# A change to a kernel

A Trainium2 kernel in raw Bass. Each change is traced through the code before it is run; then its result is given, and at the end why.

## The inputs

The reference program's inputs, by name, type and shape:

~~~text
L0_attn_x: float32 [2, 4096, 256]
L0_attn_time_mix_k: float32 [256]
L0_attn_time_mix_v: float32 [256]
L0_attn_time_mix_r: float32 [256]
L0_attn_W_k: float32 [256, 256]
L0_attn_W_v: float32 [256, 256]
L0_attn_W_r: float32 [256, 256]
L0_attn_W_o: float32 [256, 256]
L0_attn_time_decay: float32 [256]
L0_attn_time_first: float32 [256]
L0_ffn_w1_w: float32 [1024, 256]
L0_ffn_w1_s: float32 [1024]
L0_ffn_w2_w: float32 [1024, 256]
L0_ffn_w2_s: float32 [1024]
L0_ffn_h1_w: float32 [1024, 1024]
L0_ffn_h1_s: float32 [1024]
L0_ffn_h2_w: float32 [1024, 1024]
L0_ffn_h2_s: float32 [1024]
L0_ffn_w3_w: float32 [256, 1024]
L0_ffn_w3_s: float32 [256]
~~~

## The kernel

This version passes the check below. Parts that the changes do not touch are left out, as marked.

~~~python
import itertools
from contextlib import ExitStack
import numpy as np
from concourse import mybir
F32 = mybir.dt.float32
F32R = mybir.dt.float32r
BF16 = mybir.dt.bfloat16
U16 = mybir.dt.uint16
I32 = mybir.dt.int32
ALU = mybir.AluOpType
ACT = mybir.ActivationFunctionType
AX_X = mybir.AxisListType.X
P = 128
# ... lines 14 to 23 left out
class Tally:
    def __init__(self, ctx, nc, name, per, unit=1, ahead=1, like=None):
        self.sem = like.sem if like else ctx.enter_context(nc.semaphore(name))
# ... lines 27 to 29 left out
    def at(self, tile, k=None):
        k = self.per if k is None else k
        return tile * (self.per * self.unit) + (self.ahead * self.per + k) * self.unit
# ... lines 33 to 35 left out
class Chain:
    def __init__(self, ctx, nc, name, per=0):
        self.sem = ctx.enter_context(nc.semaphore(name))
        self.per, self.n = per, 0
    def link(self, instruction):
        instruction.then_inc(self.sem, 1)
        self.n += 1
# ... lines 43 to 48 left out
    def __init__(self, ctx, nc, chunks, seqs, halves, seg, banks, tok, dve_chain, pool_chain, ahead, seqs_ahead, like=None):
        n_seqs, blocks = len(seqs), len(seqs) * halves
        self.seqs = slice(seqs[0], seqs[-1] + 1)
        self.pairs = seqs
        self.blocks = range(seqs[0] * halves, (seqs[-1] + 1) * halves)
        self.cols = slice(seqs[0] * seg, (seqs[-1] + 1) * seg)
        self.banks, self.tok = banks, tok
# ... lines 56 to 61 left out
        self.pe_kvr = by_chunk("pe_kvr", 3 * chunks, like and like.pe_kvr)
        self.pe_wo = by_seq("pe_wo", n_seqs, like and like.pe_wo)
        self.pe_x2T = by_chunk("pe_x2T", chunks, like and like.pe_x2T)
        self.act_x = by_chunk("act_x", 2 + chunks, like and like.act_x)
        self.act_kvr = by_chunk("act_kvr", 3 * chunks, like and like.act_kvr)
        self.act_exp = by_chunk("act_exp", 5, like and like.act_exp)
        self.act_x2 = by_chunk("act_x2", chunks, like and like.act_x2)
        self.act_seed = by_seq("act_seed", n_seqs, like and like.act_seed)
        self.act_x1 = by_seq("act_x1", n_seqs, like and like.act_x1)
        self.act_norm1 = by_seq("act_norm1", blocks, like and like.act_norm1)
        self.act_norm2 = by_seq("act_norm2", blocks, like and like.act_norm2)
        self.dve_mix = by_chunk("dve_mix", 3 * chunks, like and like.dve_mix)
# ... lines 74 to 79 left out
def build(nc, x, vectors, w_mix, w_ffn, s3, out):
    n_seq, T, D = x.shape
    DC = D // P
    H = 1024
    HC = H // P
    TILE = 512
    SEG = TILE // n_seq
    HALVES = SEG // P
    NB = TILE // P
    NT = T // SEG
# ... lines 90 to 92 left out
    HALF = Q // 2
    QC = HC // 2
    STEPS, SLOTS = 7, 7
    HALF_STEPS = 2 * 2 * STEPS
# ... lines 97 to 100 left out
    out_tiles = out.rearrange("n (i h p) d -> n i p h d", h=HALVES, p=P)
    with ExitStack() as ctx:
        def sb(name, shape, dt=F32):
            return ctx.enter_context(nc.sbuf_tensor(name, shape, dt))
        def overlay(name, shape, dt):
            with nc.sbuf_tensor(name, shape, dt) as t:
# ... lines 107 to 112 left out
        DONE = (2, 4, 6, 17, 23)
# ... lines 114 to 119 left out
        seq = sb("seq", [P, DC, n_seq, SEG + 1])
# ... lines 121 to 127 left out
        v_sb = sb("v_sb", [P, DC, TILE])
        x1_next = sb("x1_next", [P, NB, D])
# ... lines 130 to 140 left out
        s3_row = sb("s3_row", [P, D])
        ident = sb("ident", [P, P])
        carry_x = sb("carry_x", [P, DC, n_seq, 1])
        carry_p = sb("carry_p", [P, DC, n_seq, 1])
# ... lines 145 to 160 left out
        acc0, acc1, acc2 = (ctx.enter_context(nc.psum_tensor(f"acc{i}", [P, 1024], F32)) for i in range(3))
        att = ctx.enter_context(nc.psum_tensor("att", [P, 1024], F32))
        BANK = [t[:, 512 * h:512 * (h + 1)] for t in (acc0, acc1, acc2, att) for h in range(2)]
        PAIRS = [(BANK[a], BANK[a + 1]) for a in (0, 4, 6, 2, 0, 4, 2, 4)]
        REUSE = {4: 1, 5: 2, 6: 4, 7: 6}
        KVR_BANK = [2, 3, 0, 1, 2, 3]
        X = [acc0, acc2]
        Y = [acc2, acc0]
        Z = acc1
        B11, T1, B21, B22, T2, T3, T4, B12 = range(8)
# ... lines 171 to 177 stand in the diff
        PLAIN_BANKS = [((acc2, att), (acc0, acc1)), ((acc2, acc0), (acc2, acc0))]
        GATE_BANKS = [[BANK[b] for b in order] for order in ((4, 5, 6, 7, 2, 3, 1, 6), (0, 1, 4, 5, 2, 3, 4, 5))]
# ... lines 180 to 185 stand in the diff
        def flat(slot):
            return slot.rearrange("p c o -> p (c o)").bitcast(F32)
        scratch = nc.dram_tensor("scratch", [2, STEPS + 1, 2, P, HALF], F32, kind="Internal").ap()
        w_plain = nc.dram_tensor("w_plain", [P, W3], F32, kind="Internal").ap()
        tmk, tmv, tmr, decay, first = (vec[:, DC * j:DC * (j + 1)] for j in range(5))
        s1, s2, sh1, sh2 = (vec[:, 5 * DC + HC * j:5 * DC + HC * (j + 1)] for j in range(4))
        norm_ch = norm[:].rearrange("p (c t) -> p c t", c=DC)
        out_tok = mix_v[:].rearrange("p c t -> p (c t)").rearrange("p (b d) -> p b d", b=NB)
# ... lines 194 to 197 left out
        now, before = seq[:, :, :, 1:], seq[:, :, :, 0:SEG]
# ... lines 199 to 205 left out
        ld_const = ctx.enter_context(nc.semaphore("ld_const"))
        ld_first = [ctx.enter_context(nc.semaphore(f"ld_first{n}")) for n in range(n_seq)]
        ld_w, through_w3, ld_s3 = (ctx.enter_context(nc.semaphore(n)) for n in ("ld_w", "through_w3", "ld_s3"))
        ld_raw = [[ctx.enter_context(nc.semaphore(f"ld_raw{l + 1}_{k}")) for k in range(4)] for l in range(2)]
        ld_eighth = [ctx.enter_context(nc.semaphore(f"ld_eighth{l + 1}")) for l in range(2)]
        sums = [ctx.enter_context(nc.semaphore(f"sums{l + 1}")) for l in range(2)]
        st_block = [[ctx.enter_context(nc.semaphore(f"st_block{l + 1}_{k}")) for k in range(4)] for l in range(2)]
        st_sum = [[ctx.enter_context(nc.semaphore(f"st_sum{l + 1}_{k}")) for k in range(4)] for l in range(2)]
        setup_pool = ctx.enter_context(nc.semaphore("setup_pool"))
        setup_dve = ctx.enter_context(nc.semaphore("setup_dve"))
        setup_ident = ctx.enter_context(nc.semaphore("setup_ident"))
        spare = ctx.enter_context(nc.semaphore("spare"))
        flag_sum = ctx.enter_context(nc.semaphore("flag_sum"))
        flag_set = ctx.enter_context(nc.semaphore("flag_set"))
        low_done = ctx.enter_context(nc.semaphore("low_done"))
        ld_stage = ctx.enter_context(nc.semaphore("ld_stage"))
# ... lines 222 to 230 left out
        FIRST = [Mixing(ctx, nc, DC, range(1), HALVES, SEG, FIRST_BANKS[0], by_block(norm_first), *first_chains, ahead=0, seqs_ahead=0)]
        FIRST.append(Mixing(ctx, nc, DC, range(1, 2), HALVES, SEG, FIRST_BANKS[1], by_block(norm_first), *first_chains, ahead=1, seqs_ahead=1,
                            like=FIRST[0]))
        WHOLE = Mixing(ctx, nc, DC, range(n_seq), HALVES, SEG, [BANK[b] for b in (6, 7, 6, 7)], by_block(norm[:]),
                       Chain(ctx, nc, "dve_chain", 40), Chain(ctx, nc, "pool_chain", 28), ahead=1, seqs_ahead=0, like=FIRST[0])
        pe_a, pe_b, pe_half, pe_w3 = (tally(n, k) for n, k in (("pe_a", HC), ("pe_b", HC), ("pe_half", HALF_STEPS), ("pe_w3", 2)))
# ... lines 237 to 242 left out
        act_g11, act_g12, act_g22, act_g21 = (tally(n, 2 * QC) for n in ("act_g11", "act_g12", "act_g22", "act_g21"))
# ... lines 244 to 246 left out
        dve_loB11, dve_loT1, dve_loT23, dve_loB22, dve_loB21, dve_loT4 = (tally(f"dve_lo{n}", 1) for n in (
            "B11", "T1", "T23", "B22", "B21", "T4"))
        act_hiG11, act_hiG12, act_hiG22, act_hiG21 = (tally(f"act_hiG{n}", 1) for n in (11, 12, 22, 21))
        dve_loG11, dve_loG12, dve_loG22, dve_loG21 = (tally(f"dve_loG{n}", 1) for n in (11, 12, 22, 21))
        dve_fin = tally("dve_fin", 2)
        dve_seed, pool_rstd = tally("dve_seed", 2), tally("pool_rstd", 2)
        ld_ring = [tally(f"ld_ring{k}", USES, 16) for k in range(SLOTS)]
        ld_x = tally("ld_x", n_seq, 16)
# ... lines 255 to 261 stand in the diff
        first_y = ctx.enter_context(nc.semaphore("first_y"))
        first_moments = ctx.enter_context(nc.semaphore("first_moments"))
        first_seed = ctx.enter_context(nc.semaphore("first_seed"))
        first_rstd = ctx.enter_context(nc.semaphore("first_rstd"))
# ... lines 266 to 271 left out
        def _(sp):
# ... lines 273 to 281 left out
            def keep_x1(t, parts=None):
                sp.wait_ge(WHOLE.act_x1.sem, WHOLE.act_x1.at(t))
                stand_alone(sp, spare, t)
                for n in range(n_seq):
                    st_x1.add(sp.dma_start(out_tiles[n, t], x1_next[:, HALVES * n:HALVES * (n + 1), :]))
            def stored(i):
                sp.wait_ge(st_out.sem, st_out.at(i))
# ... lines 289 to 297 stand in the diff
                    src = AREA[block][:, HALF * (n % 2):HALF * (n % 2 + 1)]
                    sp.wait_ge(ld_raw[0][block], 16)
                else:
                    src = scratch[1, PLAIN_WEIGHTS[n // 2], n % 2]
                    sp.wait_ge(st_block[1][n // 2], 16)
                if n < SLOTS:
# ... lines 304 to 313 stand in the diff
                    if l == 0:
                        load_plain(1, n)
                    else:
                        sp.sem_inc(ld_ring[n].sem, (USES - 2) * 16)
                        load_ring(n)
            def to_scratch(l, step, src, stored):
                sp.dma_start(scratch[l, step].rearrange("h p f -> p h f"), src.rearrange("p (h f) -> p h f", h=2)).then_inc(stored, 16)
# ... lines 321 to 331 left out
            def store_sum(l, k):
                step, src = ((S1, S1_), (S3, S3_), (S2, S2_), (S4, S4_))[k]
                sp.wait_ge(sums[l], k + 1)
                to_scratch(l, step, src, st_sum[l][k])
            for n in range(n_seq):
                sp.dma_start(x_in[:, HALVES * n:HALVES * (n + 1), :], x_tiles[n, 0]).then_inc(ld_first[n], 16)
# ... lines 338 to 356 left out
            sp.dma_start(s3_row[:], s3.broadcast_to([P, D])).then_inc(ld_s3, 16)
            for n in range(n_seq):
                sp.wait_ge(ld_first[n], 16)
            sp.sem_inc(ld_x.sem, 2 * 16 * n_seq)
            load_x(1)
            keep_blocks(1, range(4))
            store_sum(0, 0)
# ... lines 364 to 379 stand in the diff
            sp.wait_ge(low_done, DONE[3] + 2)
            sp.wait_ge(st_sum[0][3], 16)
            load_area(1, A12_)
            for k in range(4):
                store_sum(1, k)
            load_x(2)
            refill_plain(1, range(SLOTS))
            keep_x1(1)
            stored(0)
            with sp.Fori(1, NT - 2) as i:
                refill(i)
# ... lines 391 to 403 stand in the diff
                t.start(pe)
            def keep_warm(n, moving, bank=BANK[3]):
                bank = bank[:, 0:moving.free_size()]
                for _ in range(n):
                    pe.matmul(bank, ident[:], moving, start=True, stop=True)
            def transposed(s, bank, b, c):
                return pe.transpose(bank[:, b * P:(b + 1) * P], s.tok[:, b, c * P:(c + 1) * P], ident[:])
# ... lines 411 to 416 left out
            def project(s, t, chunks=range(3 * DC)):
                for j in chunks:
                    which, e = divmod(j, DC)
                    src = (mix_k, mix_v, mix_r)[which]
                    pe.wait_ge(s.dve_mix.sem, s.dve_mix.at(t, (which + 1) * DC))
                    if s is WHOLE and j >= 2:
                        pe.wait_ge(s.act_kvr.sem, s.act_kvr.at(t, j - 1))
                    elif j >= 4:
                        pe.wait_ge(s.act_kvr.sem, s.act_kvr.at(t, j - 3))
                    for c in range(DC):
                        mm = pe.matmul(s.banks[KVR_BANK[j]][:, s.cols], wm[:, which, c, e * P:(e + 1) * P], src[:, c, s.cols],
                                       start=(c == 0), stop=(c == DC - 1))
                    s.pe_kvr.add(mm)
            def project_out(s, t):
                pe.wait_ge(s.act_seed.sem, s.act_seed.at(t))
                if s is not WHOLE:
                    for c in range(DC):
                        if c == 0:
                            pe.wait_ge(first_y, 1 + FIRST.index(s))
# ... lines 436 to 451 left out
            def transpose_x2(s, t):
                pe.wait_ge(s.act_x1.sem, s.act_x1.at(t))
# ... lines 454 to 466 left out
            def mlp(exact, part):
# ... lines 468 to 470 left out
                def gate(i, chunks=range(HC)):
                    pe.wait_ge(WHOLE.dve_x2.sem, WHOLE.dve_x2.at(i))
                    for m, j in itertools.product(chunks, range(2)):
# ... lines 474 to 481 left out
                        w, done, bank = (w1, w2)[j], (pe_a, pe_b)[j], PAIRS[m][j]
                        for c in range(DC):
                            pe.matmul(bank[:], w[:, c, m * P:(m + 1) * P], act(x2_hi[:, c, :]), start=(c == 0), stop=False)
# ... lines 485 to 491 stand in the diff
                        n = 2 * STEPS * l + 2 * s + h
                        pe.wait_ge(ld_ring[n % SLOTS].sem, ld_ring[n % SLOTS].at(i, n // SLOTS + 1))
                        if l == 0 and k == T4:
                            pe.wait_ge(dve_lo6.sem, dve_lo6.at(i))
                        elif l == 0:
                            rest = {B11: dve_lo01, T1: dve_lo01, B21: dve_lo23, B22: dve_lo23, T2: dve_lo45, T3: dve_lo45}[k]
# ... lines 498 to 511 left out
                def free(i, l, k):
                    if l == 0 and k in (B11, T1):
                        pe.wait_ge(dve_prod.sem, dve_prod.at(i, {B11: 5, T1: 7}[k]))
                    if l == 1 and k == B11:
                        pe.wait_ge(act_g11.sem, act_g11.at(i, QC))
                    if l == 1 and k == T1:
                        pe.wait_ge(dve_c12.sem, dve_c12.at(i, 1))
                    if k in (B21, T2):
                        pe.wait_ge(act_p1.sem, act_p1.at(i, l + 1))
                    if k == B22:
                        pe.wait_ge(act_p5.sem, act_p5.at(i, l + 1))
                    if k == T3:
# ... lines 524 to 531 stand in the diff
                                  skip_group_check=True)
                        mm = pe.matmul(bank, act(op_lo[:, k, c, at:at + P]), w3[:, chunks + c, :], start=False,
                                       stop=(chunks > 0 and c == QC - 1), skip_group_check=True)
                    return mm
                def last(i, between=None):
                    pe.wait_ge(dve_c12.sem, dve_c12.at(i))
                    pe.wait_ge(dve_loG12.sem, dve_loG12.at(i))
                    accumulate(2, T1, 0, True)
                    accumulate(3, T1, 0, False)
                    pe.wait_ge(dve_loG22.sem, dve_loG22.at(i))
# ... lines 542 to 551 stand in the diff
                def sum_flags(k):
                    pe.wait_ge(low_done, DONE[k])
# ... lines 554 to 559 stand in the diff
                    accumulate(1, B11, 0, False)
                    pe.wait_ge(dve_loG21.sem, dve_loG21.at(0))
                    accumulate(0, B21, QC, False)
                    pe_w3.add(accumulate(1, B21, QC, False))
                    transpose_x2(WHOLE, 1)
# ... lines 565 to 571 stand in the diff
                def gate_first(n, chunks=range(HC)):
                    s = FIRST[n]
                    pe.wait_ge(s.dve_x2.sem, s.dve_x2.at(0))
                    for m in chunks:
                        bank = GATE_BANKS[n][m]
                        if n == 0 and m == 0:
                            pe.wait_ge(ld_w, 16 * 2)
                        if n == 0 and m in (4, 5):
                            pe.wait_ge(FIRST[1].act_kvr.sem, FIRST[1].act_kvr.at(0, m + 1))
# ... lines 581 to 594 left out
                def plain(l, s, block, halves=(0, 1)):
                    k, bank = PLAIN_OPERANDS[block % 2][s], PLAIN_BANKS[l][s][block // 2]
# ... lines 597 to 646 left out
                if part == 2:
# ... lines 648 to 654 left out
                    transpose_x(WHOLE, 1)
                    plain(0, 1, 0, [1])
                    plain(0, 1, 1)
# ... lines 658 to 666 stand in the diff
                        plain(1, 0, block)
                    plain(1, 1, 0)
                    plain(1, 1, 1)
# ... lines 670 to 675 left out
                pe.sem_inc(pe_half.sem, HALF_STEPS - PLAIN_STEPS)
# ... lines 677 to 712 left out
            early_seq, late_seq = FIRST
# ... lines 714 to 719 left out
            pe.wait_ge(early_seq.act_kvr.sem, early_seq.act_kvr.at(0))
# ... lines 721 to 723 left out
            pe.wait_ge(early_seq.act_x1.sem, early_seq.act_x1.at(0))
            pe.wait_ge(setup_dve, 1)
            pe.wait_ge(low_done, DONE[0])
# ... lines 727 to 764 left out
        def _(act):
# ... lines 766 to 771 left out
            def ln1(s, t):
                if s is WHOLE:
                    act.wait_ge(pool_rstd.sem, pool_rstd.at(t - 1, 1))
                else:
                    act.wait_ge(*((first_moments, 1), (first_rstd, 1))[FIRST.index(s)])
                normalise(s, x_in, s.act_norm1)
            def ln2(s, t):
# ... lines 779 to 782 left out
                else:
                    act.wait_ge(first_moments, 2 + FIRST.index(s))
                act.wait_ge(s.act_x1.sem, s.act_x1.at(t))
                normalise(s, x1_next, s.act_norm2)
            def copy_x(s, t):
                if s is WHOLE:
                    act.wait_ge(s.pool_num.sem, s.pool_num.at(t - 1))
                    act.wait_ge(s.act_x.sem, s.act_x.at(t - 1))
                s.act_x.add(act.activation(seq[:, :, s.seqs, 0:1], carry_x[:, :, s.seqs], ACT.Copy))
                for c in range(DC):
                    act.wait_ge(s.pe_xT.sem, s.pe_xT.at(t, c + 1))
                    s.act_x.add(act.activation(now[:, c, s.seqs], s.banks[c][:].rearrange("p (n t) -> p n t", n=n_seq)[:, s.seqs], ACT.Copy))
                act.wait_ge(s.act_x.sem, s.act_x.at(t, 3))
                s.act_x.add(act.activation(carry_x[:, :, s.seqs], seq[:, :, s.seqs, SEG:SEG + 1], ACT.Copy))
            def copy_kvr(s, t, chunks=range(3 * DC)):
# ... lines 798 to 803 stand in the diff
                ap, sign = ((fresh, -1.0), (norm_ch, 1.0), (mix_v, 1.0), (mix_k, -1.0))[k]
                s.act_exp.add(act.activation(ap[:, :, s.cols], ap[:, :, s.cols], ACT.Exp, scale=sign))
            def exp_r(s, t):
                act.wait_ge(s.act_kvr.sem, s.act_kvr.at(t))
                s.act_exp.add(act.activation(r_sb[:, :, s.cols], r_sb[:, :, s.cols], ACT.Exp, scale=-1.0))
            def seed_x(s, t):
                act.wait_ge(s.act_kvr.sem, s.act_kvr.at(t))
# ... lines 811 to 819 left out
            def copy_x1(s, t):
                if s is WHOLE:
                    act.wait_ge(st_x1.sem, st_x1.at(t - 1))
                if s is not WHOLE:
                    first_bank, second_bank = WO_BANKS[FIRST.index(s)]
                    act.wait_ge(first_wo, 1 + FIRST.index(s))
                    act.activation(x1_next[:, s.blocks[0], :], first_bank[:, s.cols], ACT.Copy).then_inc(first_x1, 1)
# ... lines 827 to 848 left out
            def hi23(i, g):
                act.wait_ge(dve_prod.sem, dve_prod.at(i, QC + 2 * g + 2))
                hi(slice(B21, B22 + 1), PAIR_OF[g], act_hi23)
            def hi45(i, g):
                act.wait_ge(dve_t23.sem, dve_t23.at(i, g + 1))
                hi(slice(T2, T3 + 1), PAIR_OF[g], act_hi45)
            def hi6(i):
# ... lines 856 to 862 stand in the diff
                if l == 0:
                    act.wait_ge(dve_prod.sem, dve_prod.at(i))
# ... lines 865 to 867 left out
            def p5(i, l):
                part(i, l, T1, Z, C22, act_p5)
# ... lines 870 to 873 left out
            def g12(i, l):
                act.wait_ge(dve_c12.sem, dve_c12.at(i, l + 1))
                for c in range(QC):
                    gelu(l, B12, parts[:, C12, c, :], c, c, act_g12)
            def g22(i, l):
                act.wait_ge(dve_c22.sem, dve_c22.at(i, l + 1))
# ... lines 880 to 886 stand in the diff
                act.wait_ge(pe_half.sem, pe_half.at(i, 2 * STEPS * (l + 1)))
                for c in range(QC):
                    gelu(l, B21, X[l][:, c * SEG:(c + 1) * SEG], c, QC + c, act_g21)
            def hiB11(i):
                act.wait_ge(act_g11.sem, act_g11.at(i, QC))
                hi(B11, ALL, act_hiB11)
# ... lines 893 to 907 left out
            def hiG12(i):
                act.wait_ge(act_g12.sem, act_g12.at(i))
# ... lines 910 to 928 left out
            def gelu_plain(l, row, s):
                done = ((act_g11, act_g12), (act_g21, act_g22))[row][s]
                src, block = PLAIN_BANKS[l][s][row], PLAIN_OPERANDS[row][s]
                if s == 0:
                    act.wait_ge(first_rows.sem, first_rows.at(0, 2 * l + row + 1))
                else:
                    act.wait_ge(pe_half.sem, pe_half.at(0, 8 * l + 4 * row + 4))
                for c in range(QC):
                    gelu(l, block, src[:, c * SEG:(c + 1) * SEG], c, row * QC + c, done)
            checked = [0]
# ... lines 939 to 950 left out
            def check_half(n):
                sem, value = (ld_ring[n].sem, ld_ring[n].at(0, 2)) if n < SLOTS else (ld_eighth[1], 16)
                check_piece(CHECK_AT[3] + n, flat(PLAIN_SLOTS[1][n]), sem, value)
            def check_w3():
                check_piece(CHECK_AT[3] + 8, w_raw[:, W3_AT:W3_AT + W3], through_w3, 16 * 2)
            def check_sum(l, k):
                check_piece(CHECK_AT[4] + 4 * l + k, (S1_, S3_, S2_, S4_)[k], sums[l], k + 1)
            early_seq, late_seq = FIRST
            act.activation(warm_act[:], zeros[:], ACT.Exp)
            ln1(early_seq, 0)
# ... lines 961 to 970 stand in the diff
            copy_x(late_seq, 0)
            seed_x(early_seq, 0)
            check_gate(0)
            check_gate(1)
            assert checked[0] == DONE[0]
# ... lines 976 to 1024 left out
            copy_x(WHOLE, 1)
            check_sum(0, 1)
            check_half(7)
# ... lines 1028 to 1054 stand in the diff
            gelu_plain(1, 1, 1)
            round_x2(WHOLE, 1)
            for t in (act_hi45, act_hi6, act_p1, act_p5, act_u2, act_hiT23, act_hiT4, act_hiB11, act_hiT1, act_hiB21, act_hiB22,
                      act_hiG11, act_hiG12, act_hiG21, act_hiG22):
                act.sem_inc(t.sem, t.per)
            with act.Fori(1, NT - 1) as i:
# ... lines 1061 to 1157 left out
        def _(dve):
# ... lines 1159 to 1162 left out
            def link(s, instruction):
                s.dve_chain.link(instruction)
            def settle(s, t):
                s.dve_chain.wait(dve, t)
# ... lines 1167 to 1183 left out
            def newton_steps(s, blocks):
# ... lines 1185 to 1193 left out
                dve.scalar_tensor_tensor(offset[:, b], moments[:, b, 0], -1.0, y, ALU.mult, ALU.mult).then_inc(first_moments, 1)
# ... lines 1195 to 1200 left out
            def mix_difference(s, t):
                dve.wait_ge(s.act_x.sem, s.act_x.at(t, 1 + DC))
# ... lines 1203 to 1214 left out
            def running_max(s, t, c):
                if s is not WHOLE:
                    dve.wait_ge(s.act_kvr.sem, s.act_kvr.at(t, c + 1))
                if c == 0:
                    if s is WHOLE:
                        dve.wait_ge(s.act_kvr.sem, s.act_kvr.at(t, DC))
                    dve.wait_ge(s.dve_mix.sem, s.dve_mix.at(t))
                    link(s, dve.tensor_copy(seq[:, :, s.seqs, 0:1], carry_p[:, :, s.seqs]))
                    settle(s, t)
                for n in s.pairs:
                    link(s, dve.tensor_tensor_scan(
                        now[:, c, n, :], decay[:, c:c + 1].broadcast_to([P, SEG]), by_seq(k_sb[:])[:, c, n, :],
                        carry_p[:, c, n, :], ALU.add, ALU.max))
# ... lines 1228 to 1233 stand in the diff
                for c in range(DC):
                    link(s, dve.scalar_tensor_tensor(by_seq(mix_k[:])[:, c, s.seqs], k4[:, c], first[:, c:c + 1], p4[:, c], ALU.add, ALU.subtract))
            def next_exponents(s, t):
                k4, p4 = by_seq(k_sb[:])[:, :, s.seqs], before[:, :, s.seqs]
                for c in range(DC):
                    link(s, dve.scalar_tensor_tensor(by_seq(norm_ch)[:, c, s.seqs], p4[:, c], decay[:, c:c + 1], k4[:, c], ALU.add, ALU.subtract))
# ... lines 1240 to 1243 left out
            def now_clamps(s, t, k):
                e = mix_k[:, :, s.cols]
                dve.wait_ge(s.pe_kvr.sem, s.pe_kvr.at(t, 2 * DC))
                s.dve_pre.add(dve.tensor_scalar(mix_v[:, :, s.cols], e, 0.0, -CLAMP, ALU.min, ALU.max))
                dve.wait_ge(s.dve_pre.sem, s.dve_pre.at(t, k + 1))
                s.dve_pre.add(dve.tensor_scalar(e, e, 0.0, CLAMP, ALU.max, ALU.min))
            def next_clamps(s, t, k):
                g = norm_ch[:, :, s.cols]
                if s is WHOLE:
                    dve.wait_ge(dve_prod.sem, dve_prod.at(t - 1))
                s.dve_pre.add(dve.tensor_scalar(fresh[:, :, s.cols], g, 0.0, CLAMP, ALU.max, ALU.min))
                dve.wait_ge(s.dve_pre.sem, s.dve_pre.at(t, k + 1))
                s.dve_pre.add(dve.tensor_scalar(g, g, 0.0, -CLAMP, ALU.min, ALU.max))
# ... lines 1257 to 1259 left out
            def first_exponents(s, t):
                next_exponents(s, t)
                settle(s, t)
                next_clamps(s, t, 0)
                now_exponents(s, t)
                settle(s, t)
                now_clamps(s, t, 2)
            def gain(s, t):
                dve.wait_ge(s.act_exp.sem, s.act_exp.at(t, 2))
                new = fresh[:, :, s.cols]
                link(s, dve.tensor_tensor(new, new, v_sb[:, :, s.cols], ALU.mult))
            def recurrence(s, t, c):
                if c == 0:
                    settle(s, t)
                    link(s, dve.tensor_copy(seq[:, :, s.seqs, 0:1], carry_q[:, :, s.seqs]))
                for n in s.pairs:
                    link(s, dve.tensor_tensor_scan(
                        now[:, c, n, :], by_seq(norm_ch)[:, c, n, :], by_seq(fresh[:])[:, c, n, :],
# ... lines 1278 to 1281 left out
            def denominator(s, t):
                dve.wait_ge(s.act_exp.sem, s.act_exp.at(t, 5 if s is FIRST[1] else 4))
# ... lines 1284 to 1294 left out
            def weigh_first(s, c):
                if c == 0:
                    dve.wait_ge(first_num, 1 + FIRST.index(s))
# ... lines 1298 to 1309 left out
            def ln2_statistics(s, t):
                if s is not WHOLE:
                    dve.wait_ge(first_x1, 1 + FIRST.index(s))
                    settle(s, t)
                    link(s, dve.bn_stats(stats[:, s.blocks[0], :], x1_next[:, s.blocks[0], :]))
                    dve.wait_ge(s.act_x1.sem, s.act_x1.at(t))
# ... lines 1316 to 1320 left out
                dve.wait_ge(s.act_x1.sem, s.act_x1.at(t))
# ... lines 1322 to 1351 left out
            def lo_plain(k, done, n):
                dve.wait_ge(pool_hi.sem, pool_hi.at(0, n))
                lo(k, ALL, done)
# ... lines 1355 to 1374 left out
            def lo23(i, g):
                dve.wait_ge(act_hi23.sem, act_hi23.at(i, g + 1))
                lo(slice(B21, B22 + 1), PAIR_OF[g], dve_lo23)
            def lo45(i, g):
                dve.wait_ge(act_hi45.sem, act_hi45.at(i, g + 1))
                lo(slice(T2, T3 + 1), PAIR_OF[g], dve_lo45)
            def lo6(i):
# ... lines 1382 to 1388 stand in the diff
                dve_c12.add(dve.tensor_tensor(parts[:, C12, :, :], by_chunk(Z), parts[:, C12, :, :], ALU.add))
            def c22(i, l):
                after(i, l, T3)
                dve.wait_ge(act_p5.sem, act_p5.at(i, l + 1))
                dve_c22.add(dve.tensor_tensor(parts[:, C22, :, :], by_chunk(X[l]), parts[:, C22, :, :], ALU.add))
            def t1b(i):
                dve.wait_ge(act_g11.sem, act_g11.at(i, QC))
                dve.wait_ge(act_g12.sem, act_g12.at(i, QC))
# ... lines 1397 to 1435 left out
            def finish(i, k, j):
                dve.wait_ge(pe_w3.sem, pe_w3.at(i, k))
                dve_fin.add(dve.tensor_tensor(out_tok[:, 2 * j:2 * j + 2, :], Z[:, 2 * D * j:2 * D * (j + 1)].rearrange("p (b d) -> p b d", b=2),
                                              s3_row[:].rearrange("p (a d) -> p a d", a=1).broadcast_to([P, 2, D]), ALU.mult))
            def combine(l, k, dst, a, b, op):
                if k:
                    dve.wait_ge(sums[l], k)
                dve.tensor_tensor(dst, a, b, op).then_inc(sums[l], 1)
            def block_sum(l, k):
                for block in ((A21_, A22_), (A11_,), (), (A12_,))[k]:
                    dve.wait_ge(ld_raw[l][block], 16)
                if l == 0:
                    over, kept = ((A22_, 3), (A21_, None), (A11_, 0), (A12_, 1))[k]
                    if kept is not None:
                        dve.wait_ge(st_block[0][kept], 16)
                    for n in (2 * FIRST_BLOCKS.index(over), 2 * FIRST_BLOCKS.index(over) + 1):
                        if n < SLOTS:
                            dve.wait_ge(ld_ring[n].sem, ld_ring[n].at(0, 1))
                        else:
                            dve.wait_ge(ld_eighth[0], 16)
                a21, a22, a11, a12 = AREA
                dst, a, b, op = ((S1_, a21, a22, ALU.add), (S3_, a11, a21, ALU.subtract), (S2_, S1_, a11, ALU.subtract), (S4_, a12, S2_, ALU.subtract))[k]
                combine(l, k, dst, a, b, op)
            def set_flag(k):
                dve.wait_ge(flag_sum, k + 1)
# ... lines 1461 to 1474 stand in the diff
            ln1_statistics(early_seq, 0)
            reciprocal_deviation(early_seq, 0, early_seq.blocks)
# ... lines 1477 to 1479 left out
            dve.wait_ge(ld_const, 16 * 2)
            dve.wait_ge(setup_pool, 2)
# ... lines 1482 to 1489 stand in the diff
                recurrence(early_seq, 0, c)
            denominator(early_seq, 0)
            gated_denominator(early_seq, 0)
            invert(early_seq, 0)
            for c in range(DC):
                weigh_first(early_seq, c)
# ... lines 1496 to 1550 left out
            block_sum(0, 2)
            mix(WHOLE, 1, 1)
            mix(WHOLE, 1, 2)
            block_sum(0, 3)
            running_max(WHOLE, 1, 0)
# ... lines 1556 to 1573 stand in the diff
            block_sum(1, 3)
            lo_plain(B21, dve_loG21, 6)
            ln2_statistics(WHOLE, 1)
            seed(WHOLE, 1, WHOLE.blocks, dve_seed.add)
# ... lines 1578 to 1587 stand in the diff
                dve.wait_ge(st_sum[1][k], 16)
            for t in (dve_t1, dve_t23, dve_t4, dve_lo45, dve_lo6, dve_c12, dve_c22, dve_t1b, dve_t23b, dve_t4b, dve_loT23, dve_loT4):
                dve.sem_inc(t.sem, t.per)
            with dve.Fori(1, NT - 1) as i:
# ... lines 1592 to 1685 left out
            c22(i, 1)
            loT4(i)
            loG12(i)
# ... lines 1689 to 1696 stand in the diff
            def settle(s, t):
                s.pool_chain.wait(pool, t)
            def newton_steps(s, t, blocks, finished):
                b = slice(blocks[0], blocks[-1] + 1)
                h, y, u = half_var[:, b], rstd[:, b], newton[:, b]
                s.pool_chain.link(pool.tensor_tensor(mean_neg[:, b], zeros[:, b], moments[:, b, 0], ALU.subtract))
# ... lines 1703 to 1715 left out
            def numerator(s, t):
                if s is not FIRST[1]:
                    pool.wait_ge(s.dve_den.sem, s.dve_den.at(t))
                pool.wait_ge(s.act_exp.sem, s.act_exp.at(t, 5 if s is FIRST[1] else 4))
# ... lines 1720 to 1730 left out
            def hi_plain(l, row, s):
                ready = ((act_g11, act_g12), (act_g21, act_g22))[row][s]
                k = PLAIN_OPERANDS[row][s]
                pool.wait_ge(ready.sem, ready.at(0, (l + 1) * QC))
                if s == 0:
                    pool.wait_ge(first_rows.sem, first_rows.at(0, 2 * l + 2))
                else:
                    pool.wait_ge(pe_half.sem, pe_half.at(0, 8 * l + (6, 8)[row]))
                pool_hi.add(pool.tensor_copy(op_hi[:, k, :, :], blocks8[:, k, :, :]))
# ... lines 1740 to 1754 left out
            pool.memset(carry_p[:], LOWEST).then_inc(setup_pool, 1)
            pool.wait_ge(setup_pool, 2)
            pool.wait_ge(first_seed, 1)
            newton_steps(FIRST[1], 0, FIRST[1].blocks, lambda instruction: instruction.then_inc(first_rstd, 1))
            for s in FIRST:
                numerator(s, 0)
            pool.sem_inc(WHOLE.pool_chain.sem, WHOLE.pool_chain.per)
            tile_newton(1, 1)
# ... lines 1763 to 1770 stand in the diff
            hi_plain(1, 1, 1)
            add_out(0, (0, 1))
            pool.sem_inc(pool_rstd.sem, 1)
            pool.sem_inc(WHOLE.pool_chain.sem, WHOLE.pool_chain.per - WHOLE.pool_chain.n)
            WHOLE.pool_chain.n = 0
            with pool.Fori(1, NT - 1) as i:
# ... lines 1777 to 1811 left out
~~~

## The check

Each version is built for the chip and then run in the instruction-level simulator with its race detector on. The run must end, and the outputs must be finite and agree with the reference within bounds. A version can fail by a data race, a semaphore race, a deadlock, NaN or inf, wrong values, a read of memory that it has not written, or a refusal by the build. The simulator fills memory that was never written with NaN and refuses most reads of bytes that still belong to an earlier tile.

## Change 1, to the kernel above

~~~diff
--- before.py
+++ after.py
@@ -171,7 +171,11 @@
         OPERANDS = [(B11, T1, B21, T2, B22, T3, T4), (B11, T1, T2, B22, T3, B21, T4)]
         A11, S1, A12, S2, S4, S3, A22, A21 = range(STEPS + 1)
         WEIGHTS = [(A11, S1, A12, S2, S4, S3, A22), (A11, S1, S2, S4, S3, A12, A22)]
+        LAST_OPERANDS = [(B11, T1, T2, B21, T3, B22, T4), OPERANDS[1]]
+        LAST_WEIGHTS = [(A11, S1, S2, A12, S3, S4, A22), WEIGHTS[1]]
         C12, C22 = 0, 1
+        def operands(t):
+            return LAST_OPERANDS if isinstance(t, int) and t == NT - 1 else OPERANDS
         PLAIN_STEPS = 2 * 2 * 4
         PLAIN_WEIGHTS = (A11, A12, A21, A22)
         PLAIN_OPERANDS = ((B11, T1), (B21, B22))
@@ -180,6 +184,7 @@
         FIRST_BANKS = ([BANK[b] for b in (6, 7, 4, 5)], BANK[0:4])
         WO_BANKS = [[BANK[b] for b in pair] for pair in ((6, 7), (3, 1))]
         FLAG_BANK = [BANK[b] for b in (7, 0, 0, 4, 4)]
+        LAST_BLOCK = BANK[6][:, 0:D]
         PAIR_OF, ALL = (slice(0, 2), slice(2, 4)), slice(0, QC)
         eighth = [t[:, T4, :, :].rearrange("p c t -> p (c t)").rearrange("p (c o) -> p c o", c=2) for t in (op_hi, op_lo)]
         PLAIN_SLOTS = [[ring[:, k, :, :] for k in range(SLOTS)] + [eighth[l]] for l in range(2)]
@@ -255,7 +260,8 @@
         st_out = tally("st_out", n_seq, 16, ahead=0)
         sp_stored = tally("sp_stored", 1)
         st_x1 = tally("st_x1", n_seq, 16)
-        dve_last, st_last = (ctx.enter_context(nc.semaphore(n)) for n in ("dve_last", "st_last"))
+        dve_last, st_last, pe_block = (ctx.enter_context(nc.semaphore(n)) for n in ("dve_last", "st_last", "pe_block"))
+        first_scan = ctx.enter_context(nc.semaphore("first_scan"))
         first_wo = ctx.enter_context(nc.semaphore("first_wo"))
         first_x1 = ctx.enter_context(nc.semaphore("first_x1"))
         first_num = ctx.enter_context(nc.semaphore("first_num"))
@@ -289,9 +295,9 @@
                 sp.sem_inc(sp_stored.sem, 1)
             def fill(n, src):
                 ld_ring[n % SLOTS].add(sp.dma_start(ring[:, n % SLOTS, :, :].rearrange("p c o -> p (c o)").bitcast(F32), src))
-            def load_ring(n):
+            def load_ring(n, weights=WEIGHTS):
                 l, s, h = n // (2 * STEPS), n // 2 % STEPS, n % 2
-                fill(n, scratch[l, WEIGHTS[l][s], h])
+                fill(n, scratch[l, weights[l][s], h])
             def load_plain(l, n):
                 if l == 0:
                     block = FIRST_BLOCKS[n // 2]
@@ -304,10 +310,10 @@
                     fill(n, src)
                 else:
                     sp.dma_start(flat(eighth[l]), src).then_inc(ld_eighth[l], 16)
-            def refill(i, last=False):
+            def refill(i, last=False, following=WEIGHTS):
                 for n in range(HALF_STEPS - SLOTS if last else HALF_STEPS):
                     sp.wait_ge(pe_half.sem, pe_half.at(i, n + 1))
-                    load_ring((n + SLOTS) % HALF_STEPS)
+                    load_ring((n + SLOTS) % HALF_STEPS, LAST_WEIGHTS if last else following if n + SLOTS >= HALF_STEPS else WEIGHTS)
             def refill_plain(l, steps):
                 for n in steps:
                     sp.wait_ge(pe_half.sem, pe_half.at(0, 8 * l + n + 1))
@@ -364,16 +370,14 @@
             keep_x1(0)
             store_sum(0, 1)
             load_plain(1, SLOTS)
-            refill_plain(0, range(4))
-            store_sum(0, 2)
-            refill_plain(0, range(4, 5))
-            store_sum(0, 3)
-            refill_plain(0, range(5, SLOTS))
+            refill_plain(0, range(SLOTS))
             sp.wait_ge(low_done, 9)
             sp.wait_ge(st_sum[0][0], 16)
             load_area(1, A22_)
             sp.wait_ge(st_sum[0][1], 16)
             load_area(1, A21_)
+            store_sum(0, 2)
+            store_sum(0, 3)
             sp.wait_ge(low_done, DONE[3] + 1)
             sp.wait_ge(st_sum[0][2], 16)
             load_area(1, A11_)
@@ -391,13 +395,15 @@
                 load_x(i + 2)
                 keep_x1(i + 1)
                 stored(i)
-            refill(NT - 2)
+            refill(NT - 2, following=LAST_WEIGHTS)
             stored(NT - 2)
             refill(NT - 1, last=True)
-            for k, j in enumerate((1, 0)):
-                sp.wait_ge(dve_last, 2 * k + 2)
-                sp.dma_start(out_tiles[j, NT - 1], out_tok[:, HALVES * j:HALVES * (j + 1), :]).then_inc(st_last, 16)
-            sp.wait_ge(st_last, 16 * n_seq)
+            sp.wait_ge(dve_last, 2)
+            sp.dma_start(out_tiles[1, NT - 1], out_tok[:, HALVES:2 * HALVES, :]).then_inc(st_last, 16)
+            for b in range(HALVES):
+                sp.wait_ge(dve_last, 2 * b + 4)
+                sp.dma_start(out_tiles[0, NT - 1][:, b, :], out_tok[:, b, :]).then_inc(st_last, 16)
+            sp.wait_ge(st_last, 16 * (1 + HALVES))
         @block.tensor
         def _(pe):
             for t in (pe_a, pe_b, pe_half, pe_w3):
@@ -485,7 +491,7 @@
                             mm = pe.matmul(bank[:], w[:, c, m * P:(m + 1) * P], act(x2_lo[:, c, :]), start=False, stop=(c == DC - 1))
                         done.add(mm)
                 def step(i, l, s, halves=(0, 1)):
-                    k = OPERANDS[l][s]
+                    k = operands(i)[l][s]
                     begins = k in (B11, T1)
                     bank = {B11: X[l], T1: Z, B21: Y[l], T2: X[l], B22: Z, T3: X[l], T4: X[l]}[k]
                     for h in halves:
@@ -524,8 +530,8 @@
                         pe.wait_ge(act_u2.sem, act_u2.at(i, l + 1))
                     if k == T4:
                         pe.wait_ge(dve_c22.sem, dve_c22.at(i, l + 1))
-                def accumulate(b, k, chunks, start):
-                    bank = Z[:, b * D:(b + 1) * D]
+                def accumulate(b, k, chunks, start, bank=None):
+                    bank = Z[:, b * D:(b + 1) * D] if bank is None else bank
                     for c in range(QC):
                         at = (b % 2) * P
                         pe.matmul(bank, act(op_hi[:, k, c, at:at + P]), w3[:, chunks + c, :], start=(start and c == 0), stop=False,
@@ -542,10 +548,16 @@
                     accumulate(2, B22, QC, False)
                     pe_w3.add(accumulate(3, B22, QC, False))
                     pe.wait_ge(dve_loG11.sem, dve_loG11.at(i))
+                    if between is None:
+                        accumulate(0, B11, 0, True, LAST_BLOCK)
+                        accumulate(1, B11, 0, True)
+                        pe.wait_ge(dve_loG21.sem, dve_loG21.at(i))
+                        accumulate(0, B21, QC, False, LAST_BLOCK).then_inc(pe_block, 1)
+                        accumulate(1, B21, QC, False).then_inc(pe_block, 1)
+                        return
                     accumulate(0, B11, 0, True)
                     accumulate(1, B11, 0, False)
-                    if between:
-                        between()
+                    between()
                     pe.wait_ge(dve_loG21.sem, dve_loG21.at(i))
                     accumulate(0, B21, QC, False)
                     pe_w3.add(accumulate(1, B21, QC, False))
@@ -554,6 +566,8 @@
                     pe.matmul(FLAG_BANK[k][0:1, 0:CHECKS[k]], ones[:], low_sums[:, CHECK_AT[k]:CHECK_AT[k] + CHECKS[k]],
                               start=True, stop=True).then_inc(flag_sum, 1)
                 def first_last():
+                    pe.wait_ge(act_g12.sem, act_g12.at(0, 2 * QC))
+                    sum_flags(4)
                     pe.wait_ge(act_g22.sem, act_g22.at(0, QC))
                     pe.wait_ge(dve_loG11.sem, dve_loG11.at(0))
                     accumulate(0, B11, 0, True)
@@ -565,7 +579,6 @@
                     pe.wait_ge(dve_loG12.sem, dve_loG12.at(0))
                     accumulate(2, T1, 0, True)
                     accumulate(3, T1, 0, False)
-                    sum_flags(4)
                     pe.wait_ge(dve_loG22.sem, dve_loG22.at(0))
                     accumulate(2, B22, QC, False)
                     pe_w3.add(accumulate(3, B22, QC, False))
@@ -658,9 +671,9 @@
                     project(WHOLE, 1, [0, 1])
                     plain(0, 1, 2)
                     plain(0, 1, 3)
-                    project(WHOLE, 1, [2, 3, 4])
+                    project(WHOLE, 1, [2, 3])
                     sum_flags(3)
-                    project(WHOLE, 1, [5])
+                    project(WHOLE, 1, [4, 5])
                     return
                 if part == 3:
                     for block in range(4):
@@ -798,6 +811,8 @@
                 for j in chunks:
                     which, e = divmod(j, DC)
                     act.wait_ge(s.pe_kvr.sem, s.pe_kvr.at(t, j + 1))
+                    if s is FIRST[0] and which == 0:
+                        act.wait_ge(first_scan, e + 1)
                     s.act_kvr.add(act.activation((k_sb, v_sb, r_sb)[which][:, e, s.cols], s.banks[KVR_BANK[j]][:, s.cols], ACT.Copy))
             def exp(s, t, k):
                 act.wait_ge(s.dve_pre.sem, s.dve_pre.at(t, (1, 2, 3, 4)[k] if isinstance(t, int) and t < 2 else (3, 4, 1, 2)[k]))
@@ -856,7 +871,7 @@
                 act.wait_ge(dve_t4.sem, dve_t4.at(i))
                 hi(T4, ALL, act_hi6)
             def part(i, l, k, src, dst, done):
-                act.wait_ge(pe_half.sem, pe_half.at(i, 2 * STEPS * l + 2 * (OPERANDS[l].index(k) + 1)))
+                act.wait_ge(pe_half.sem, pe_half.at(i, 2 * STEPS * l + 2 * (operands(i)[l].index(k) + 1)))
                 done.add(act.activation(parts[:, dst, :, :], src[:].rearrange("p (m t) -> p m t", m=QC), ACT.Copy))
             def p1(i, l):
                 act.wait_ge(pe_half.sem, pe_half.at(i, 2 * STEPS * l + 2))
@@ -880,7 +895,7 @@
                 for c in range(QC):
                     gelu(l, B22, parts[:, C22, c, :], c, QC + c, act_g22)
             def g11(i, l):
-                act.wait_ge(pe_half.sem, pe_half.at(i, 2 * STEPS * l + 2 * (OPERANDS[l].index(B21) + 1)))
+                act.wait_ge(pe_half.sem, pe_half.at(i, 2 * STEPS * l + 2 * (operands(i)[l].index(B21) + 1)))
                 for c in range(QC):
                     gelu(l, B11, Y[l][:, c * SEG:(c + 1) * SEG], c, c, act_g11)
             def g21(i, l):
@@ -961,10 +976,9 @@
             copy_x(early_seq, 0)
             copy_kvr(early_seq, 0, [0, 1])
             ln1(late_seq, 0)
-            copy_kvr(early_seq, 0, [2, 3])
             exp(early_seq, 0, 0)
             exp(early_seq, 0, 1)
-            copy_kvr(early_seq, 0, [4, 5])
+            copy_kvr(early_seq, 0, range(2, 3 * DC))
             exp(early_seq, 0, 2)
             exp(early_seq, 0, 3)
             exp_r(early_seq, 0)
@@ -1028,27 +1042,26 @@
             check_half(0)
             gelu_plain(0, 0, 1)
             copy_kvr(WHOLE, 1, [0, 1])
-            for n in range(1, 6):
+            for n in range(1, SLOTS):
                 check_half(n)
+            assert checked[0] == DONE[3]
             copy_kvr(WHOLE, 1, [2])
-            check_half(6)
-            assert checked[0] == DONE[3]
+            gelu_plain(0, 1, 1)
             copy_kvr(WHOLE, 1, [3])
             for k in range(4):
                 exp(WHOLE, 1, k)
             copy_kvr(WHOLE, 1, [4, 5])
             exp_r(WHOLE, 1)
             seed_x(WHOLE, 1)
-            gelu_plain(0, 1, 1)
-            gelu_plain(1, 0, 0)
             check_sum(0, 2)
             check_sum(0, 3)
+            gelu_plain(1, 0, 0)
             check_sum(1, 0)
             gelu_plain(1, 1, 0)
             check_sum(1, 1)
-            check_sum(1, 2)
             gelu_plain(1, 0, 1)
             copy_x1(WHOLE, 1)
+            check_sum(1, 2)
             check_sum(1, 3)
             assert checked[0] == DONE[4]
             ln2(WHOLE, 1)
@@ -1228,6 +1241,20 @@
                 if c == DC - 1:
                     settle(s, t)
                     link(s, dve.tensor_copy(carry_p[:, :, s.seqs], seq[:, :, s.seqs, SEG:SEG + 1]))
+            def first_running_max(s):
+                dve.wait_ge(s.dve_mix.sem, s.dve_mix.at(0))
+                dve.wait_ge(s.act_x.sem, s.act_x.at(0))
+                link(s, dve.tensor_copy(seq[:, :, s.seqs, 0:1], carry_p[:, :, s.seqs]))
+                settle(s, 0)
+                n = s.pairs[0]
+                for c in range(DC):
+                    dve.wait_ge(s.pe_kvr.sem, s.pe_kvr.at(0, c + 1))
+                    dve.tensor_tensor_scan(
+                        now[:, c, n, :], decay[:, c:c + 1].broadcast_to([P, SEG]), s.banks[KVR_BANK[c]][:, s.cols],
+                        carry_p[:, c, n, :], ALU.add, ALU.max).then_inc(first_scan, 1)
+                dve.wait_ge(first_scan, DC)
+                link(s, dve.tensor_copy(carry_p[:, :, s.seqs], seq[:, :, s.seqs, SEG:SEG + 1]))
+                dve.wait_ge(s.act_kvr.sem, s.act_kvr.at(0, DC))
             def now_exponents(s, t):
                 k4, p4 = by_seq(k_sb[:])[:, :, s.seqs], before[:, :, s.seqs]
                 dve.wait_ge(s.pe_kvr.sem, s.pe_kvr.at(t, DC))
@@ -1382,7 +1409,7 @@
                 dve.wait_ge(act_hi6.sem, act_hi6.at(i))
                 lo(T4, ALL, dve_lo6)
             def after(i, l, k):
-                dve.wait_ge(pe_half.sem, pe_half.at(i, 2 * STEPS * l + 2 * (OPERANDS[l].index(k) + 1)))
+                dve.wait_ge(pe_half.sem, pe_half.at(i, 2 * STEPS * l + 2 * (operands(i)[l].index(k) + 1)))
             def c12(i, l):
                 after(i, l, B22)
                 dve.wait_ge(act_u2.sem, act_u2.at(i, l + 1))
@@ -1461,14 +1488,19 @@
                 dve.tensor_reduce(low_max[:, k:k + 1], FLAG_BANK[k][0:1, 0:CHECKS[k]], AX_X, ALU.max).then_inc(flag_set, 1)
                 dve.wait_ge(flag_set, 2 * k + 1)
                 dve.tensor_scalar(general[:, k:k + 1], low_max[:, k:k + 1], 1.0, None, ALU.min).then_inc(flag_set, 1)
-            def finish_last(k, j):
-                tok = out_tok[:, 2 * j:2 * j + 2, :]
-                dve.wait_ge(pe_w3.sem, pe_w3.at(NT - 1, k))
-                dve.tensor_tensor(tok, Z[:, 2 * D * j:2 * D * (j + 1)].rearrange("p (b d) -> p b d", b=2),
+            def finish_last():
+                dve.wait_ge(WHOLE.act_x1.sem, WHOLE.act_x1.at(NT - 1))
+                pair = out_tok[:, 2:4, :]
+                dve.wait_ge(pe_w3.sem, pe_w3.at(NT - 1, 1))
+                dve.tensor_tensor(pair, Z[:, 2 * D:4 * D].rearrange("p (b d) -> p b d", b=2),
                                   s3_row[:].rearrange("p (a d) -> p a d", a=1).broadcast_to([P, 2, D]), ALU.mult).then_inc(dve_last, 1)
-                dve.wait_ge(dve_last, 2 * k - 1)
-                dve.wait_ge(WHOLE.act_x1.sem, WHOLE.act_x1.at(NT - 1))
-                dve.tensor_tensor(tok, tok, x1_next[:, 2 * j:2 * j + 2, :], ALU.add).then_inc(dve_last, 1)
+                dve.wait_ge(dve_last, 1)
+                dve.tensor_tensor(pair, pair, x1_next[:, 2:4, :], ALU.add).then_inc(dve_last, 1)
+                for b, bank in enumerate((LAST_BLOCK, Z[:, D:2 * D])):
+                    dve.wait_ge(pe_block, b + 1)
+                    dve.tensor_tensor(out_tok[:, b, :], bank, s3_row[:], ALU.mult).then_inc(dve_last, 1)
+                    dve.wait_ge(dve_last, 2 * b + 3)
+                    dve.tensor_tensor(out_tok[:, b, :], out_tok[:, b, :], x1_next[:, b, :], ALU.add).then_inc(dve_last, 1)
             dve.memset(ones[:], 1.0).then_inc(setup_dve, 1)
             early_seq, late_seq = FIRST
             dve.wait_ge(ld_first[0], 16)
@@ -1482,8 +1514,7 @@
             mix_difference(early_seq, 0)
             for which in range(3):
                 mix(early_seq, 0, which)
-            for c in range(DC):
-                running_max(early_seq, 0, c)
+            first_running_max(early_seq)
             first_exponents(early_seq, 0)
             gain(early_seq, 0)
             for c in range(DC):
@@ -1556,18 +1587,23 @@
             running_max(WHOLE, 1, 1)
             lo_plain(B11, dve_loB11, 1)
             lo_plain(B21, dve_loB21, 2)
-            first_exponents(WHOLE, 1)
+            next_exponents(WHOLE, 1)
+            settle(WHOLE, 1)
+            next_clamps(WHOLE, 1, 0)
             set_flag(3)
+            now_exponents(WHOLE, 1)
+            settle(WHOLE, 1)
+            now_clamps(WHOLE, 1, 2)
             lo_plain(T1, dve_loT1, 3)
-            block_sum(1, 0)
             gain(WHOLE, 1)
             recurrence(WHOLE, 1, 0)
             recurrence(WHOLE, 1, 1)
+            lo_plain(B22, dve_loB22, 4)
+            block_sum(1, 0)
             denominator(WHOLE, 1)
             gated_denominator(WHOLE, 1)
             invert(WHOLE, 1)
             weigh(WHOLE, 1)
-            lo_plain(B22, dve_loB22, 4)
             block_sum(1, 1)
             lo_plain(B11, dve_loG11, 5)
             block_sum(1, 2)
@@ -1578,10 +1614,10 @@
             dve.wait_ge(dve_seed.sem, dve_seed.at(0, 2))
             newton_steps(FIRST[0], WHOLE.blocks)
             lo_plain(T1, dve_loG12, 7)
+            set_flag(4)
             lo_plain(B22, dve_loG22, 8)
             finish(0, 1, 0)
             rest_x2(WHOLE, 1)
-            set_flag(4)
             finish(0, 2, 1)
             WHOLE.dve_chain.end_tile()
             for k in range(4):
@@ -1689,8 +1725,7 @@
             loG22(i)
             loG11(i)
             loG21(i)
-            finish_last(1, 1)
-            finish_last(2, 0)
+            finish_last()
         @block.gpsimd
         def _(pool):
             pool_rstd.start(pool)
@@ -1763,8 +1798,8 @@
             hi_plain(0, 0, 0)
             hi_plain(0, 1, 0)
             hi_plain(0, 0, 1)
+            hi_plain(0, 1, 1)
             numerator(WHOLE, 1)
-            hi_plain(0, 1, 1)
             hi_plain(1, 0, 0)
             hi_plain(1, 1, 0)
             hi_plain(1, 0, 1)
~~~

### Trace

1. The hunks, in order.
   - LAST_OPERANDS, LAST_WEIGHTS and `operands(t)`: step order for tile NT-1.
   - LAST_BLOCK = BANK[6][:, 0:D], the first half of att.
   - Semaphores pe_block and first_scan.
   - load_ring and refill take a weight order.
   - SP: store_sum(0,2) and store_sum(0,3) move after load_area A22_ and A21_.
   - SP tail: three stores on dve_last and st_last.
   - PE: step, accumulate and last; sum_flags(4) moves to the head of first_last; sum_flags(3) moves before project chunk 4.
   - ACT: copy_kvr waits on first_scan; copies, checks and gelus are reordered.
   - DVE: first_running_max reads PSUM; after() and finish_last change; the tile-1 order changes.
   - Pool: hi_plain(0,1,1) moves before numerator(WHOLE,1).

2. Does the ring deliver the order that PE consumes? Layer 0 becomes operands B11,T1,T2,B21,T3,B22,T4 with weights A11,S1,S2,A12,S3,S4,A22. Before, the pairs were B21-A12, T2-S2, B22-S4, T3-S3; the pairing is kept. HALF_STEPS is 28, SLOTS 7. `refill(NT - 2, following=LAST_WEIGHTS)` at n=21..27 gives n+7=28..34, so ring steps 0..6 of the next tile in the last order. At n=20, step 27 belongs to the current tile with WEIGHTS. `refill(NT-1, last=True)` runs n=0..20 and loads 7..27 in LAST_WEIGHTS. Half-steps 0..6 cover s=0..3 (h=0), and 7 is s=3, h=1; both come from the last order. The sequence closes.

3. Do the step banks tolerate the new order? B21 goes to Y[0]=acc2, T2 to X[0]=acc0, T3 to X, B22 to Z. Old: B11(X), T1(Z), B21(Y), T2(X), B22(Z), T3(X), T4(X). New: B11, T1, T2, B21, T3, B22, T4. In `free`, B21 and T2 both wait act_p1 (the copy of X after half-step 2), so that wait serves in either order. B22 waits act_p5, whose `part(i, l, T1, Z, C22, act_p5)` follows T1 through operands(i). T3 waits in lines left out; T4 waits dve_c22, after T3. act_u2 presumably reads X after T2, by its index, and T3 waits on it. c12 waits after B22 and reads Z; c22 waits after T3 and reads X. PE now does T3 before B22: T3 depends on u2, which depends on T2. ACT's u2 and p5 order sits in lines left out; both are produced from earlier PE steps (T2, T1), so no cycle appears.

4. Is `operands(i)` reached with an int at the last tile? The tails call `c22(i, 1)` and the like under names not wholly printed; `finish_last` uses NT-1, and `l=1` is the same in both orders. Layer 0 on ACT and DVE shares the function with PE, so a consistent i gives a consistent order. In loops, i is not an int, so OPERANDS. Calls for tile 0 use plain steps.

5. `act_hi` and `dve_lo` for layer 0: step waits dve_lo01, lo23, lo45 or, for T4, lo6 by k. T2 earlier needs lo45 before lo23's B21. DVE produces lo23 and lo45 without needing PE step B21: lo45 needs act_hi45, which needs dve_t23, an elementwise difference. No wait on PE beyond the tile's earlier steps is printed, so it only delays.

6. LAST_BLOCK is bank 6, att. Who else uses it at the last tile? `gate` uses PAIRS in acc and att; WHOLE banks are 6,7, for projection and transposes of a next tile, which does not exist for NT-1. The last users are gate pairs, drained by ACT and DVE products before the steps run. `last` with between None is reached after all steps; dve_loG11 depends on g11, after act_g11, after those reads. Is `between` None only at NT-1? The old code had `if between:`, so None was the no-between call; the loop call must pass one for next-tile work. The loop body is left out. pe_w3 is added once for NT-1; finish_last waits at(NT-1, 1), the first add.

7. Z after that. Blocks 2 and 3 sit in Z[:, 2D:4D]; D=256 (`DC * P`; acc 1024 wide with 4 blocks), so bank 3, and block 1 sits in Z[256:512], bank 2. Block 0 moves to bank 6, 256 columns. `accumulate(1, B11, 0, True)` now starts bank 2; formerly block 0 did, with block 1 on start False. Both groups now own their banks. On stop: `stop=(chunks > 0 and c == QC - 1)` holds for B21 with QC.

8. Bank conflict: DVE reads LAST_BLOCK after pe_block 1 while PE writes bank 2. The Trainium skill's PSUM page says different banks run clean. DVE reads Z[:, 2D:4D] in bank 3 after pe_w3 while PE writes banks 6 and 2; this closes too. For bank 2 the wait is pe_block ≥ 2, on the last matmul.

9. dve_last counts: pair mult 1, wait 1, add 2; b=0 mult 3, wait 2*0+3=3, add 4; b=1 mult 5, wait 5, add 6. SP waits 2, 4, 6. st_last totals 16*3=48 = 16*(1+HALVES) with HALVES=2. n_seq is 2, SEG 256. out_tok aliases mix_v, whose reuse was safe after stored(NT-2): did finish_last ever wait for st_out? Earlier tiles finish through add_out on Pool; at NT-1 the reuse of out_tok is ordered through SP: `stored(NT - 2)` waits st_out, `refill(NT - 1, last=True)` loads the ring behind it, PE's steps wait ld_ring, and finish_last waits pe_w3. This closes. `out_tiles[0, NT-1][:, b, :]` is [P, D], matching.

10. first_running_max: scan reads PSUM bank 2 or 3 of s.banks (KVR_BANK[0..1]=2,3), i.e. for FIRST[0] BANK[4], BANK[5]. Operand legality: data0 is SBUF decay, data1 is PSUM; one PSUM tensor, legal. ACT's copy of the same bank waits first_scan ≥ e+1, so the two never read together. Does PE write that bank next? project waits act_kvr for j>=4, at(j-3); j=4 uses KVR_BANK 2 and waits act_kvr 1, after the scan. Covered. Columns: s.cols of FIRST[0] is 0:256, shape [P, 256] = SEG; match.
    first_scan: two scans unordered with each other, both on DVE; an increment by one engine in FIFO, so thresholds 1 and 2 hold. The scan overwrites `now`=seq[..., 1:], which mix_difference and mixes read; the dve_mix wait covers them, and the act_x wait covers carry_x's read. The seq column 0 copy: linked and settled. carry_p update waits first_scan 2, i.e. both scans complete, so carry_p reads are done. Its chain: link before, and wait DC.
    Chain count: early_seq formerly linked two scans; now two fewer links. end_tile or a per figure for first_chains is in lines left out; `per=0` is the default for Chain and settle for t=0 counts n, so counts adapt. Before now_exponents reads `before`, settle follows next_exponents only; next_exponents reads `before`=seq[..., 0:SEG] after first_scan DC; column 0 settled. k_sb: act_kvr at DC waited. carry_p copy outstanding is settled later, before recurrence writes seq.

11. Deadlock at that place: ACT `copy_kvr(early,[0,1])` waits first_scan, then `ln1(late_seq,0)` follows. DVE's scans need mix and PE kvr for j=0,1, which need only copy_x(early), issued earlier. ACT then exp 0, 1 before copies 2 onward. exp 0 needs dve_pre 1: next_clamps(early,0), after settle; exp 1 needs dve_pre 2. next_clamps writes norm_ch and fresh for s.cols; now_exponents waits pe_kvr at DC; now_clamps waits pe_kvr 2*DC=4, and PE j=2,3 have no act_kvr wait. PE j=2,3 use banks KVR 0,1, i.e. 6,7, where transposes were copied earlier. No cycle. now_clamps writes mix_v after j=2,3 read it. exp 1 wants only dve_pre 2. gain needs act_exp 2 and v_sb: formerly copies 2,3 preceded exp 0, so act_exp 2 implied v_sb written.

12. Now ACT order is exp 0, exp 1, copies 2,3,4,5. Does `gain` wait on act_kvr for v? It waits `dve.wait_ge(s.act_exp.sem, s.act_exp.at(t, 2))` and reads `v_sb[:, :, s.cols]`. The act_kvr wait in first_running_max is only DC=2, the k copies. Between stand now_exponents (pe_kvr DC), settle, now_clamps (pe_kvr 2*DC, dve_pre); pe_kvr 4 says that the banks are filled, not that ACT copied. Lines 1240–1243, between next_exponents and now_clamps, hold the head of another function; lines 1257–1259 end next_clamps or hold another function. first_exponents is fully printed and gain too. So v_sb copies j=2,3 are issued on ACT after the exp that raises act_exp to 2, and nothing makes gain wait for them.

13. Could another wait cover it? dve_pre at now_clamps counts DVE's own work. The scan path waits nothing further from ACT. now_clamps' wait on pe_kvr 4 is before ACT copies. Thus gain may read v_sb while ACT writes it, and at first use v_sb is unwritten memory. In time: exp 1 finishes, DVE wakes; ACT's copy of j=2 begins at about the same moment and takes over 200 ns, with j=3 after it. DVE has also to do now_exponents and now_clamps, which follow next_clamps: two ops, settle, two clamps. ACT's two exps each cover DC*256=512 columns, then two 256-column copies. Either may come first; the race stands regardless.

14. Remaining places, briefly. The tile-1 gain for WHOLE still has copies 2,3 before exp. Flag 4 moves to before act_g22; FLAG_BANK[4] is BANK[4], guarded by act_g12 2*QC; check_sum(1,3) precedes ln2, and PE's transpose_x2 comes later. Store moves on SP keep their sums waits. hi_plain on Pool waits pe_half only.

15. Weighed: the last-tile rearrangement closes on its printed counts. The unordered pair is ACT writing v_sb in copy_kvr j=2,3 and DVE reading it in gain(FIRST[0]). The detector would be expected to report a race; a refused read of unwritten v_sb is the possible alternative should the read come early.

Verdict before the run: it fails with a data race (chance of passing: 10 in 100).

### Result

The version failed with a data race.

~~~text
RaceCondition: Single-core race (core 0)
READ(v_sb) without proper synchronization with prior op WRITE(v_sb) which is Activation instruction #14, but this READ is only synchronized with Activation instructions through #13.
Prior Instruction I-13001 : ACT Activation wait:S[pe_kvr]>=3 out=[dt.float32@v_sb_set:[[1024, 128], [1, 256]]] in=[dt.float32@att_set:[[1024, 128], [1, 256]], 0, 1, 0] func=ActivationFunctionType.Copy  update:S[act_kvr]++1
Current Instruction I-13800 : DVE TensorTensor wait:S[act_exp]>=2 out=[dt.float32@fresh_set:[[1024, 128], [512, 2], [1, 256]]] in=[dt.float32@fresh_set:[[1024, 128], [512, 2], [1, 256]], dt.float32@v_sb_set:[[1024, 128], [512, 2], [1, 256]]] op=AluOpType.mult  update:S[first_dve_chain]++1
~~~

## Trying a fix

Step 12 found it. The message's WRITE, Activation instruction #14 waiting `pe_kvr` >= 3, is `copy_kvr` chunk 2; its READ of `v_sb` is `gain`, whose `act_exp` >= 2 covers ACT only through #13. Moving chunks 2 and 3 behind both exps set it off.

~~~diff
--- before.py
+++ after.py
@@ -1294,4 +1294,6 @@
             def gain(s, t):
                 dve.wait_ge(s.act_exp.sem, s.act_exp.at(t, 2))
+                if s is FIRST[0]:
+                    dve.wait_ge(s.act_kvr.sem, s.act_kvr.at(t, 2 * DC))
                 new = fresh[:, :, s.cols]
                 link(s, dve.tensor_tensor(new, new, v_sb[:, :, s.cols], ALU.mult))
~~~

The wait for four `act_kvr` increments covers both `v_sb` copies. Those copies need only `pe_kvr` 3 and 4 and the two exps, none of which depends on `gain`, so no cycle arises. The later `act_kvr` increments follow the counted ones on ACT. The main risk is a second fault hidden behind this early one, in the reordered tile 1 or the last tile, where much of the code is left out. Chance of passing: 77 in 100.

The patched version failed with a data race.

~~~text
RaceCondition: Single-core race (core 0)
WRITE(stage2) without proper synchronization with prior op READ(stage2) which is DVE instruction #170, but this WRITE is only synchronized with DVE instructions through #169. The current op is SDMA packets on HWDGE queue of SP (qSPDynamicHW) engines 0,1,2,3,4,5,6,7,8,9,10,11,12,13,14,15 (#44 on engine 0).
Prior Instruction I-14052 : DVE TensorTensor wait:S[sums1]>=2 out=[dt.float32@stage1_set+4096:[[14336, 128], [1, 2048]]] in=[dt.float32@stage2_set+6144:[[8192, 128], [1, 2048]], dt.float32@stage1_set+4096:[[14336, 128], [1, 2048]]] op=AluOpType.subtract  update:S[sums1]++1
[cut]
~~~

### A second try, on top of the first

The first fault is gone: the run got past `gain`, and another race that it hid now shows. The prior READ, DVE instruction #170, waits `sums1` >= 2, so it is `block_sum(0, 2)`: `S2_` from `S1_` in `stage2` and `a11`. The current WRITE is a DMA on SP's queue; the message is cut before naming its instruction. `block_sum(0, 0)` puts `S1_` over `A22_`, so it is likely `load_area(1, A22_)`. Its printed guards, `low_done` 9 and `st_sum[0][0]`, cover the check and the store of `S1_`, not this later read. Before, `store_sum(0, 2)` waited `sums[0]` >= 3 ahead of that load; the change moved it behind. SP needs that wait again, without the store. `load_area(1, A11_)` still follows `store_sum(0, 3)` and its wait for 4, so `S2_`'s reader stays covered.

~~~diff
--- before.py
+++ after.py
@@ -374,4 +374,5 @@
             sp.wait_ge(low_done, 9)
             sp.wait_ge(st_sum[0][0], 16)
+            sp.wait_ge(sums[0], 3)
             load_area(1, A22_)
             sp.wait_ge(st_sum[0][1], 16)
~~~

The third `sums[0]` increment is the completion of `block_sum(0, 2)`, so the load then follows the read. No cycle is expected: the old SP order made the same wait earlier, and the loads and stores that `block_sum(0, 2)` needs are ones that SP issued before. `A21_` has no reader after `sums[0]` 2 among the sums. The reordered tile 1 and the last tile may still hide a third fault. Chance of passing: 77 in 100.

The patched version passed the check.

The pass confirms both waits in the simulator; the patched version was not run on a chip. The patch cures both faults. Neither hunk was run without the other in a passing version. The overlaps that it ends, of `load_area(1, A22_)` with `block_sum(0, 2)` and of `gain` with the `v_sb` copies, were the two races. The second message is cut before it names the DMA, and the lines that place `A22_` are left out, so the name of that load is inferred from the `over` table in `block_sum`; the new wait also stands ahead of `load_area(1, A21_)`, so the pass alone does not single it out. "`A21_` has no reader after `sums[0]` 2 among the sums" holds for the sums of layer 0, which are the ones that the load could overwrite; `block_sum(1, 0)` and `block_sum(1, 1)` read the new `a21`, after the wait for its load.

## Why change 1 failed

The deciding rule is in the code and the messages: a semaphore reached by one instruction does not cover a later one. Before the change, the v copies preceded the exps on ACT's queue, so the second exp's increment vouched for them. A chip could be harmed: the Trainium skill's architecture page says engines synchronise only through semaphores, so `gain` may read stale `v_sb` (not run).

The second fault follows a companion rule: bytes may be overwritten only after every reader has finished, and a store's completion vouches for the store's read and for what was ordered before it, not for another reader that may finish later. `store_sum(0, 2)`, placed ahead of the load, had made SP wait for the sum that also reads those bytes.

The trace in hindsight. Step 12 decided the first failure, with the right pair and wait.

Step 14 is false once and stops short once. "hi_plain on Pool waits pe_half only": it also waits `ready`, here `act_g22`. "Store moves on SP keep their sums waits" is true of the stores, whose waits are inside `store_sum`, but the trace did not ask what `load_area(1, A22_)` lost when `store_sum(0, 2)` moved behind it. That was the second race, hidden until the first was mended; the run with `gain` mended reported it, and the added `sums[0]` wait in the patched version removes it.

Two slips did not bear on the verdict. Step 1 calls LAST_BLOCK the first half of att, but D = 256 of 1024 columns is a quarter of att, half of bank 6. Step 3 says that T3's waits are left out, but the diff prints its wait on `act_u2`.

Steps 3, 5, 6 and 9 rested partly on left-out lines; the pass settles their doubts for the simulator.

To carry over. When copies are moved behind the instruction whose semaphore their consumer waits on, check which wait of the consumer still covers them. When a store helper moves past a load, check which later accesses relied on the wait inside it.
